# A change to a kernel

A Trainium2 kernel in Tile for eight cores. Each change is traced through the code before it is run; then its result is given, and at the end why.

## The inputs

From the reference program:

~~~python
kernel_name = 'mk_seq_postln_d1_jaxref_r8_83b021'
~~~

The reference program's inputs, by name, type and shape, before any split over the cores:

~~~text
L0_attn_embeddings: bfloat16 [8, 512, 128]
L0_attn_W_Q: bfloat16 [128, 128]
L0_attn_W_K: bfloat16 [128, 128]
L0_attn_W_V: bfloat16 [128, 128]
L0_ffn_gate_w: bfloat16 [128, 8]
L0_ffn_gate_b: bfloat16 [8]
L0_ffn_w1: bfloat16 [8, 128, 512]
L0_ffn_b1: bfloat16 [8, 512]
L0_ffn_w2: bfloat16 [8, 512, 128]
L0_ffn_b2: bfloat16 [8, 128]
L0_ffn_ln_g: bfloat16 [128]
L0_ffn_ln_b: bfloat16 [128]
~~~

## The kernel

This version passes the check below.

~~~python
import concourse.bass as bass
import concourse.tile as tile
from concourse import mybir
from concourse.libnrt import (
    PhysicalAddress,
    get_dma_mask_from_physical,
    logical_to_physical_core_id,
)
F32 = mybir.dt.float32
BF16 = mybir.dt.bfloat16
ALU = mybir.AluOpType
ACT = mybir.ActivationFunctionType
AX = mybir.AxisListType
ET = mybir.EngineType
NEG = -1.0e30
EPS = 1e-5
TEMP = 0.9
def input_shard_spec():
    return {"L0_attn_embeddings": (("core_a", "core_b", "hbm"), None, None)}
def _bcast(ap, parts):
    a = ap.unsqueeze(0)
    return a.broadcast_to([parts, *a.shape[1:]])
def kernel(tc, ins, outs):
    nc = tc.nc
    V, S, T, G = nc.vector, nc.scalar, nc.tensor, nc.gpsimd
    emb = ins["L0_attn_embeddings"]
    out = outs[0]
    scale = 1.0 / float(128.0) ** 0.5
    with (
        tc.sbuf_pool(name="const", bufs=1) as cp,
        tc.sbuf_pool(name="work", bufs=4) as wk,
        tc.sbuf_pool(name="hid", bufs=6) as hp,
        tc.psum_pool(name="ps", bufs=1) as ps,
    ):
        uid = [0]
        def bank(n):
            uid[0] += 1
            return ps.tile([128, 512], F32, name=f"b{uid[0]}", offset=2048 * n)
        def bankh(n):
            uid[0] += 1
            return ps.tile([128, 1024], BF16, name=f"b{uid[0]}", offset=2048 * n)
        def big(n):
            uid[0] += 1
            return ps.tile([128, 2, 512], F32, name=f"b{uid[0]}", offset=4096 * n)
        x_sb = cp.tile([128, 4, 128], BF16, name="x_sb")
        wq = cp.tile([128, 128], BF16, name="wq")
        wk_ = cp.tile([128, 128], BF16, name="wk")
        wva = cp.tile([128, 144], BF16, name="wva")
        gw = cp.tile([128, 8], BF16, name="gw")
        gb = cp.tile([128, 8], BF16, name="gb")
        w1 = cp.tile([128, 8, 512], BF16, name="w1")
        w1p = cp.tile([128, 8, 512], BF16, name="w1p")
        w2 = cp.tile([128, 8, 4, 128], BF16, name="w2")
        b2 = cp.tile([128, 2, 128], BF16, name="b2")
        lng = cp.tile([128, 128], BF16, name="lng")
        lnb = cp.tile([128, 128], BF16, name="lnb")
        w1d = ins["L0_ffn_w1"]
        w2d = ins["L0_ffn_w2"]
        def load_w1(es):
            nc.sync.dma_start(out=w1[:, es], in_=w1d[es].rearrange("e d f -> d e f"))
        def load_w2(es):
            nc.sync.dma_start(out=w2[:, es], in_=w2d[es].rearrange("e (p q) d -> p e q d", q=4))
        V.memset(b2[:], 0.0)
        x_pr = cp.tile([128, 2, 2, 128], BF16, name="x_pr")
        nc.sync.dma_start(out=x_pr[:], in_=emb[0].rearrange("(a p c) d -> p a c d", a=2, c=2))
        nc.sync.dma_start(out=wq[:], in_=ins["L0_attn_W_Q"][:, :])
        nc.sync.dma_start(out=wk_[:], in_=ins["L0_attn_W_K"][:, :])
        nc.sync.dma_start(out=wva[:, 0:128], in_=ins["L0_attn_W_V"][:, :])
        nc.sync.dma_start(out=gw[:], in_=ins["L0_ffn_gate_w"][:, :])
        nc.sync.dma_start(out=x_sb[:], in_=emb[0].rearrange("(c p) d -> p c d", p=128))
        load_w1(slice(0, 1))
        row = cp.tile([128, 8, 512], BF16, name="row")
        def load_row(es):
            nc.sync.dma_start(out=row[:, es], in_=_bcast(w1d[es, 127, :], 128))
        load_row(slice(0, 3))
        for es in (slice(1, 3), slice(3, 6)):
            if es.start > 1:
                load_row(es)
            load_w1(es)
            if es.start == 1:
                nc.sync.dma_start(out=gb[:], in_=_bcast(ins["L0_ffn_gate_b"][:], 128))
        load_w1(slice(6, 8))
        nc.sync.dma_start(out=w1p[127:128].rearrange("o e f -> o (e f)"),
                          in_=ins["L0_ffn_b1"][:, :].rearrange("e f -> (e f)").unsqueeze(0))
        load_w2(slice(0, 2))
        load_row(slice(6, 8))
        load_w2(slice(2, 4))
        load_w2(slice(4, 8))
        for k in range(2):
            nc.sync.dma_start(out=b2[8 * k:8 * k + 8, k], in_=ins["L0_ffn_b2"][:, :])
        nc.sync.dma_start(out=lnb[:], in_=_bcast(ins["L0_ffn_ln_b"][:], 128))
        nc.sync.dma_start(out=lng[:], in_=_bcast(ins["L0_ffn_ln_g"][:], 128))
        gath = [cp.tile([128, 7, 128], BF16, name=f"gath{c}") for c in range(4)]
        groups = [list(range(8))]
        with (
            tc.collective(replica_groups=groups, shared_outs=[g[:] for g in gath], sems=4) as cc,
            tc.manual_schedule(engines={ET.PE, ET.Activation, ET.DVE, ET.Pool}),
        ):
            recv = cc.sems
            negones = cp.tile([128, 128], BF16, name="negones")
            V.memset(negones[:], -1.0)
            ident = cp.tile([128, 128], BF16, name="ident")
            V.memset(ident[:], 0.0)
            dummy = cp.tile([128, 1], F32, name="dummy")
            V.memset(dummy[:], 0.0)
            S.activation(dummy[:], dummy[:], ACT.Exp)
            G.affine_select(out=ident[:], in_=ident[:], compare_op=ALU.not_equal, fill=1.0,
                            base=0, pattern=[[-1, 128]], channel_multiplier=1)
            wide = negones[:].unsqueeze(1).broadcast_to([128, 2, 128])
            wt = bank(7)
            def warm(k, wt=wt):
                for _ in range(k):
                    T.matmul(wt[:, 0:256].rearrange("p (a b) -> p a b", b=128), negones[:], wide)
            warm(8)
            maskq = cp.tile([128, 128], BF16, name="maskq")
            V.memset(maskq[:], 0.0)
            G.affine_select(out=maskq[:], in_=maskq[:], compare_op=ALU.is_ge, fill=NEG,
                            base=0, pattern=[[-1, 128]], channel_multiplier=1)
            epst = cp.tile([128, 1], F32, name="epst")
            V.memset(epst[:], EPS)
            pbs = cp.tile([128, 2, 128], BF16, name="pbs")
            V.memset(pbs[:], 0.0)
            ones = cp.tile([128, 128], BF16, name="ones")
            V.memset(ones[:], 1.0)
            mhalf = cp.tile([128, 1], F32, name="mhalf")
            V.memset(mhalf[:], -0.5)
            va = cp.tile([128, 4, 137], BF16, name="va")
            V.memset(va[:, :, 136:137], 1.0)
            x1b = cp.tile([128, 4, 128], BF16, name="x1b")
            V.memset(x1b[:, :, 127:128], 1.0)
            tieb = cp.tile([128, 8], F32, name="tieb")
            for e in range(8):
                V.memset(tieb[:, e:e + 1], -1e-6 * e)
            xt = cp.tile([128, 512], BF16, name="xt")
            qt = cp.tile([128, 512], BF16, name="qt")
            kt = cp.tile([128, 512], BF16, name="kt")
            for a in range(2):
                xt_ps = bankh(a)
                hs = slice(a * 256, a * 256 + 256)
                for b in range(2):
                    T.transpose(xt_ps[:, b * 128:(b + 1) * 128], x_pr[:, a, b, :], ident[:])
                (S.copy if a == 0 else V.tensor_copy)(
                    xt[:, hs].rearrange("d (p c) -> d p c", c=2), xt_ps[:, 0:256].rearrange("d (c p) -> d p c", c=2))
            warm(2)
            for a in range(2):
                hs = slice(a * 256, a * 256 + 256)
                q_ps = bank(2 + 2 * a)
                T.matmul(q_ps[:, 0:256], wq[:], xt[:, hs])
                S.activation(qt[:, hs], q_ps[:, 0:256], ACT.Copy, scale=scale)
                k_ps = bank(3 + 2 * a)
                T.matmul(k_ps[:, 0:256], wk_[:], xt[:, hs])
                V.tensor_copy(kt[:, hs], k_ps[:, 0:256])
            xe = cp.tile([128, 4, 136], F32, name="xe")
            G.tensor_copy(xe[:, :, 0:128], x_sb[:])
            sp = [None] * 4
            nm = [wk.tile([128, 1], F32, name="nm") for _ in range(4)]
            pq = [wk.tile([128, 512], BF16, name="pq") for _ in range(4)]
            pt = [wk.tile([128, 512], BF16, name="pt") for _ in range(4)]
            def s_mm(i, n):
                k = (i + 1) * 128
                sp[i] = bank(n)[:, 0:k]
                T.matmul(sp[i], qt[:, i * 128:(i + 1) * 128], kt[:, 0:k], start=True, stop=False)
                T.matmul(sp[i][:, k - 128:k], ident[:], maskq[:], start=False, stop=True)
                V.tensor_reduce(nm[i][:], sp[i], AX.X, ALU.max, negate=True)
            def exps(i):
                S.activation(pq[i][:, 0:(i + 1) * 128], sp[i], ACT.Exp, bias=nm[i][:])
            def p_t(i, n):
                tp = bankh(n)
                for j in range(i + 1):
                    js = slice(j * 128, (j + 1) * 128)
                    T.transpose(tp[:, js], pq[i][:, js], ident[:])
                return lambda: V.tensor_copy(pt[i][:, 0:(i + 1) * 128], tp[:, 0:(i + 1) * 128])
            w1q = w1p[:].rearrange("d e (p q) -> d e q p", q=4)
            wvt_ps = bankh(6)
            T.transpose(wvt_ps[:, 0:128], wva[:, 0:128], ident[:])
            wvt = cp.tile([128, 128], BF16, name="wvt")
            S.copy(wvt[:], wvt_ps[:, 0:128])
            G.tensor_copy(wva[:, 136:144], gw[:])
            s_mm(0, 0)
            exps(0)
            s_mm(1, 1)
            sm_ps = bank(6)
            T.matmul(sm_ps[:, 0:8], wvt[:], gw[:])
            T.matmul(sm_ps[:, 8:16], ones[:], gw[:])
            S.copy(wva[:, 128:136], sm_ps[:, 0:8])
            csgb = cp.tile([128, 16], F32, name="csgb")
            S.copy(csgb[:, 0:8], sm_ps[:, 8:16])
            def sub(e, eng=G):
                eng.tensor_tensor(w1p[0:127, e, :], w1[0:127, e, :], row[0:127, e, :], ALU.subtract)
            sub(0)
            exps(1)
            s_mm(2, 2)
            def vproj(a):
                v_ps = bank(6 + a)
                for b in range(2):
                    c = 2 * a + b
                    T.matmul(v_ps[:, b * 144:b * 144 + 144], xt[:, c * 128:(c + 1) * 128], wva[:])
                v3 = v_ps[:, 0:288].rearrange("p (b n) -> p b n", b=2)
                S.copy(va[:, 2 * a:2 * a + 2, 0:136], v3[:, :, 0:136])
                S.copy(xe[:, 2 * a:2 * a + 2, 128:136], v3[:, :, 136:144])
            vproj(0)
            cp0 = p_t(0, 4)
            cp0()
            s_mm(3, 3)
            exps(2)
            vproj(1)
            y = cp.tile([128, 4, 136], F32, name="y")
            mv = cp.tile([128, 4, 2], F32, name="mv")
            rstd = cp.tile([128, 4], F32, name="rstd")
            x1T = cp.tile([128, 4, 128], BF16, name="x1T")
            logit = cp.tile([128, 4, 8], F32, name="logit")
            m8 = cp.tile([128, 4, 8], F32, name="m8")
            p = cp.tile([128, 4, 8], F32, name="p")
            acc = cp.tile([128, 4, 128], F32, name="acc")
            xb = cp.tile([128, 4, 128], F32, name="xb")
            op = [None] * 4
            def pv(i, n):
                op[i] = bank(n)
                for j in range(i + 1):
                    T.matmul(op[i][:, 0:137], pt[i][:, j * 128:(j + 1) * 128], va[:, j, :],
                             start=(j == 0), stop=(j == i))
            def ln1(i):
                V.scalar_tensor_tensor(y[:, i, :], xe[:, i, :], op[i][:, 136:137], op[i][:, 0:136],
                                       ALU.mult, ALU.add)
                er2 = wk.tile([128, 1], F32, name="er2")
                V.tensor_scalar(er2[:], op[i][:, 136:137], EPS, op[i][:, 136:137], ALU.mult, ALU.mult)
                yield
                bs = wk.tile([128, 6], F32, name="bs")
                V.bn_stats(bs[:], y[:, i, 0:128])
                yield
                V.bn_aggr(mv[:, i, :], bs[:])
                yield
                ve = wk.tile([128, 1], F32, name="ve")
                V.tensor_scalar(ve[:], mv[:, i, 1:2], er2[:], None, ALU.add)
                G.tensor_tensor(rstd[:, i:i + 1], ve[:], mhalf[:], ALU.pow)
                yield
                V.tensor_scalar(x1b[:, i, 0:127], y[:, i, 0:127], mv[:, i, 0:1], rstd[:, i:i + 1],
                                ALU.subtract, ALU.mult)
                yield
            x1tp = {}
            def x1t_copy(i, copy):
                copy(x1T[:, i, :], x1tp[i][:, 0:128])
            def x1t_mm(i, n, copy):
                x1tp[i] = tp = bankh(n)
                T.transpose(tp[:, 0:128], x1b[:, i, :], ident[:])
                if copy is not None:
                    x1t_copy(i, copy)
            def gate(a, n0, n1):
                t2 = slice(2 * a, 2 * a + 2)
                sh = [128, 2, 8]
                cs = csgb[:, 0:8].unsqueeze(1).broadcast_to(sh)
                gbb = csgb[:, 8:16].unsqueeze(1).broadcast_to(sh)
                lg = logit[:, t2, :]
                V.tensor_tensor(lg, cs, mv[:, t2, 0:1].broadcast_to(sh), ALU.mult)
                yield
                V.tensor_tensor(lg, y[:, t2, 128:136], lg, ALU.subtract)
                yield
                V.tensor_tensor(lg, lg, rstd[:, t2].unsqueeze(2).broadcast_to(sh), ALU.mult)
                yield
                V.tensor_tensor(lg, lg, gbb, ALU.add)
                yield
                for i in (2 * a, 2 * a + 1):
                    V.max(m8[:, i, :], logit[:, i, :])
                yield
                nb = wk.tile([128, 2], F32, name="nb")
                V.tensor_tensor(nb[:], m8[:, t2, 0], m8[:, t2, 1], ALU.add)
                kp = wk.tile(sh, F32, name="kp")
                V.tensor_tensor(kp[:], lg, m8[:, t2, 1:2].broadcast_to(sh), ALU.is_ge)
                yield
                z = wk.tile(sh, F32, name="z")
                V.scalar_tensor_tensor(z[:], lg, 2.0, nb[:].unsqueeze(2).broadcast_to(sh), ALU.mult, ALU.subtract)
                if a:
                    yield
                th = wk.tile(sh, F32, name="th")
                S.activation(th[:], z[:], ACT.Tanh, scale=0.5 / TEMP)
                yield
                V.tensor_scalar(th[:], th[:], 0.5, 0.5, ALU.mult, ALU.add)
                yield
                V.tensor_tensor(p[:, t2, :], kp[:], th[:], ALU.mult)
                pb = pbs[:, a, :]
                V.tensor_tensor(pb[:, 0:16].rearrange("p (a e) -> p a e", a=2), kp[:], th[:], ALU.mult)
                yield
                tp = bankh(n0)
                T.transpose(tp[:, 0:128], pb, ident[:])
                pT = wk.tile([128, 128], BF16, name="pT")
                (V.tensor_copy if a == 0 else S.copy)(pT[:], tp[:, 0:128])
                yield
                bp = bank(n1)
                T.matmul(bp[:, 0:256], pT[:], b2[:].rearrange("k a d -> k (a d)"))
                bpv = bp[:, 0:256].rearrange("p (a d) -> p a d", a=2)
                if a == 0:
                    V.tensor_tensor(acc[:, t2, :], bpv, acc[:, t2, :], ALU.add)
                else:
                    S.copy(acc[:, t2, :], bpv)
                yield
            def resid(i):
                G.tensor_scalar(xb[:, i, :], y[:, i, 0:128], mv[:, i, 0:1], rstd[:, i:i + 1], ALU.subtract, ALU.mult)
                G.tensor_tensor(xb[:, i, :], xb[:, i, :], lnb[:], ALU.add)
            w1q = w1p[:].rearrange("d e (p q) -> d e q p", q=4)
            hps, hsb = {}, {}
            def ffn1(i, a, n):
                for b in range(2):
                    h_ps = bank(2 * n + b)
                    for f in range(4):
                        T.matmul(h_ps[:, f * 128:(f + 1) * 128], w1q[:, 2 * a + b, f, :], x1T[:, i, :])
                    h = hp.tile([128, 512], BF16, name="h")
                    S.activation(h[:], h_ps[:], ACT.Gelu)
                    hsb[i, a, b] = h
            yb = {}
            def ffn2(i, a, n, n2=None):
                y_ps = bank(n)
                yb[i, a] = ys = [y_ps[:, 0:128], y_ps[:, 128:256] if n2 is None else bank(n2)[:, 0:128]]
                for b in range(2):
                    e = 2 * a + b
                    h = hsb[i, a, b]
                    for f in range(4):
                        T.matmul(ys[b], h[:, f * 128:(f + 1) * 128], w2[:, e, f, :],
                                 start=(f == 0), stop=(f == 3))
            acc2 = cp.tile([128, 128], F32, name="acc2")
            def combine(i, a, g=None):
                for b in range(2):
                    e = 2 * a + b
                    dst = acc2[:] if i == 3 and b else acc[:, i, :]
                    if (e == 0 and i < 2) or (e == 1 and i == 3):
                        V.tensor_scalar(dst, yb[i, a][b], p[:, i, e:e + 1], None, ALU.mult)
                    else:
                        V.scalar_tensor_tensor(dst, yb[i, a][b], p[:, i, e:e + 1], dst, ALU.mult, ALU.add)
                    if b == 0 and g is not None:
                        go(g)
            def moments(src):
                bs = wk.tile([128, 6], F32, name="bs")
                V.bn_stats(bs[:], src)
                yield
                mv2 = wk.tile([128, 2], F32, name="mv2")
                V.bn_aggr(mv2[:], bs[:])
                yield
                return mv2
            def rsqrt(mv2):
                ve = wk.tile([128, 1], F32, name="ve")
                G.tensor_scalar(ve[:], mv2[:, 1:2], EPS, None, ALU.add)
                rs2 = wk.tile([128, 1], F32, name="rs2")
                G.tensor_tensor(rs2[:], ve[:], mhalf[:], ALU.pow)
                return rs2
            def finish(i):
                t = wk.tile([128, 128], F32, name="t")
                u = wk.tile([128, 128], F32, name="u")
                res = wk.tile([128, 128], BF16, name="res")
                if i < 3:
                    mv2 = yield from moments(acc[:, i, :])
                    rs2 = rsqrt(mv2)
                    V.scalar_tensor_tensor(u[:], acc[:, i, :], mv2[:, 0:1], lng[:], ALU.subtract, ALU.mult)
                    yield
                    V.scalar_tensor_tensor(t[:], u[:], rs2[:], xb[:, i, :], ALU.mult, ALU.add)
                    yield
                    mv3 = yield from moments(t[:])
                    rs3 = rsqrt(mv3)
                    yield
                    (V if i == 0 else G).tensor_scalar(res[:], t[:], mv3[:, 0:1], rs3[:], ALU.subtract, ALU.mult)
                else:
                    mv2 = yield from moments(acc[:, i, :])
                    sg = wk.tile([128, 1], F32, name="sg")
                    S.activation(sg[:], mv2[:, 1:2], ACT.Sqrt, bias=epst[:])
                    V.scalar_tensor_tensor(u[:], acc[:, i, :], mv2[:, 0:1], lng[:], ALU.subtract, ALU.mult)
                    e2 = wk.tile([128, 1], F32, name="e2")
                    V.tensor_scalar(e2[:], mv2[:, 1:2], EPS, EPS, ALU.add, ALU.mult)
                    V.scalar_tensor_tensor(t[:], xb[:, i, :], sg[:], u[:], ALU.mult, ALU.add)
                    mv3 = yield from moments(t[:])
                    sg3 = wk.tile([128, 1], F32, name="sg3")
                    S.activation(sg3[:], mv3[:, 1:2], ACT.Sqrt, bias=e2[:])
                    rs3 = wk.tile([128, 1], F32, name="rs3")
                    V.reciprocal(rs3[:], sg3[:])
                    V.tensor_scalar(res[:], t[:], mv3[:, 0:1], rs3[:], ALU.subtract, ALU.mult)
                ts = slice(i * 128, (i + 1) * 128)
                for arm in tc.SwitchCoreId([ET.Pool, ET.SP], n=256):
                    rank = arm.logical % 8
                    base = arm.logical - rank
                    if rank:
                        dst = logical_to_physical_core_id(base, arm.node_id_4)
                        pa = PhysicalAddress.from_phys(dst, node_id=arm.node_id_4)
                        cc.remote_dma(
                            gath[i][:, rank - 1], res[:], remote_sem=recv[i], pid=pa.pnc, routing_id=pa.rid,
                            dma_engine_mask=get_dma_mask_from_physical(arm.pa.phys, dst),
                        )
                    else:
                        cc.wait_entry_barrier(synchronizes=[gath[i][:]])
                        nc.sync.dma_start(out=out[0, ts], in_=res[:])
                        inc = sum(
                            get_dma_mask_from_physical(
                                logical_to_physical_core_id(base + k, arm.node_id_4), arm.pa.phys
                            ).bit_count()
                            for k in range(1, 8)
                        )
                        cc.wait_inc(recv[i], inc, acquire=[gath[i][:]])
                        nc.sync.dma_start(out=out[1:8, ts].rearrange("r p d -> p r d"), in_=gath[i][:])
                yield
            def run(*gens):
                live = list(gens)
                while live:
                    for g in list(live):
                        if next(g, g) is g:
                            live.remove(g)
            def some(queue, k):
                while queue and k:
                    if next(queue[0], queue) is queue:
                        queue.pop(0)
                    else:
                        k -= 1
            L = [ln1(i) for i in range(4)]
            def go(g, k=1):
                for _ in range(k):
                    next(g, None)
            exps(3)
            S.activation(dummy[:], dummy[:], ACT.Gelu)
            pv(0, 6)
            cp1 = p_t(1, 5)
            go(L[0], 2)
            cp1()
            cp2 = p_t(2, 4)
            pv(1, 7)
            cp3 = p_t(3, 5)
            go(L[0], 2)
            sub(1, V)
            go(L[1], 2)
            go(L[0])
            warm(4, bank(1))
            x1t_mm(0, 2, None)
            warm(4, bank(1))
            go(L[1], 2)
            x1t_copy(0, V.tensor_copy)
            ffn1(0, 0, 0)
            G.tensor_tensor(csgb[:, 8:16], gb[:], tieb[:], ALU.add)
            cp2()
            go(L[1])
            pv(2, 6)
            x1t_mm(1, 3, V.tensor_copy)
            ffn1(1, 0, 1)
            cp3()
            pv(3, 7)
            sub(2, V)
            for e in range(3, 6):
                sub(e)
            g0, g1 = gate(0, 4, 4), gate(1, 4, 4)
            go(g0)
            go(L[2])
            go(g0)
            go(L[2])
            go(g0)
            go(L[3])
            go(g0, 2)
            go(L[2])
            go(g0)
            go(L[3])
            ffn1(0, 1, 0)
            go(L[2])
            go(g0)
            go(L[3], 2)
            go(g1, 2)
            sub(6)
            sub(7)
            ffn2(0, 0, 5)
            go(g0, 2)
            combine(0, 0, g1)
            ffn1(1, 1, 1)
            ffn2(1, 0, 6)
            go(L[2])
            combine(1, 0, g1)
            ffn1(0, 2, 0)
            ffn2(0, 1, 7)
            go(g0)
            combine(0, 1, L[3])
            go(g1)
            ffn1(1, 2, 1)
            ffn2(1, 1, 5)
            x1t_mm(2, 4, V.tensor_copy)
            combine(1, 1, g1)
            go(g1)
            ffn1(0, 3, 0)
            go(g1)
            ffn2(0, 2, 6)
            go(g0)
            combine(0, 2, g1)
            ffn1(1, 3, 1)
            ffn2(1, 2, 7)
            x1t_mm(3, 4, V.tensor_copy)
            combine(1, 2, g1)
            for i in range(4):
                resid(i)
            F = [finish(i) for i in range(4)]
            ffn1(2, 0, 0)
            ffn2(0, 3, 5)
            go(g1)
            combine(0, 3)
            ffn1(2, 1, 1)
            ffn2(1, 3, 6)
            go(g1)
            go(F[0])
            combine(1, 3, F[0])
            ffn1(2, 2, 0)
            ffn2(2, 0, 7)
            go(F[0])
            go(F[1])
            combine(2, 0, F[1])
            ffn1(2, 3, 1)
            ffn2(2, 1, 5)
            go(F[0])
            go(F[1])
            combine(2, 1, F[0])
            ffn1(3, 0, 0)
            ffn2(2, 2, 6)
            go(F[0])
            go(F[1])
            combine(2, 2, F[1])
            go(F[0])
            ffn1(3, 1, 1)
            ffn2(2, 3, 7)
            go(F[1], 2)
            combine(2, 3, F[0])
            ffn1(3, 2, 0)
            ffn2(3, 0, 5)
            go(F[2])
            combine(3, 0, F[2])
            go(F[2])
            ffn1(3, 3, 1)
            S.activation(dummy[:], dummy[:], ACT.Sqrt)
            ffn2(3, 1, 6)
            go(F[1])
            combine(3, 1)
            ffn2(3, 2, 7)
            combine(3, 2, F[2])
            ffn2(3, 3, 5, 4)
            combine(3, 3, F[2])
            V.tensor_tensor(acc[:, 3, :], acc[:, 3, :], acc2[:], ALU.add)
            go(F[3])
            go(F[2], 2)
            go(F[3], 2)
            go(F[2], 9)
            go(F[3], 20)
~~~

## The check

Each version is built for the chip and then run in the instruction-level simulator with its race detector on. The run must end, and the outputs must be finite and agree with the reference within bounds. A version can fail by a data race, a semaphore race, a deadlock, NaN or inf, wrong values, a read of memory that it has not written, or a refusal by the build. The simulator fills memory that was never written with NaN and refuses most reads of bytes that still belong to an earlier tile. Tile gives a tile its slot at its first write; tiles of one tag take their slots in the order in which the code first writes them, while other ready work may be reordered; a deadlock over slots is found when the kernel is built. The race detector takes semaphore waits and drains, with what follows from them, as order. Queue order serves between TensorE's matmuls and transposes, except in the row-tile case below; on another engine it does not order a compute instruction's write after an earlier compute instruction's read, whatever the distance. It also counts as data races, when nothing orders them, two engines on one PSUM bank and 32-partition quadrant, reads included; two matmuls from different row tiles of one tiling mode into one bank and quadrant; and two Pool instructions in which different Q7 cores both read or both write the same 16 partitions, the cores being counted from each operand's start partition. A wait on an engine's compute instruction covers its earlier compute instructions. Most reads of SBUF or PSUM bytes last written under another tensor's name are refused, padding included.

## Change 1, to the kernel above

~~~diff
--- before.py
+++ after.py
@@ -72,13 +72,12 @@
         row = cp.tile([128, 8, 512], BF16, name="row")
         def load_row(es):
             nc.sync.dma_start(out=row[:, es], in_=_bcast(w1d[es, 127, :], 128))
+        nc.sync.dma_start(out=gb[:], in_=_bcast(ins["L0_ffn_gate_b"][:], 128))
         load_row(slice(0, 3))
         for es in (slice(1, 3), slice(3, 6)):
             if es.start > 1:
                 load_row(es)
             load_w1(es)
-            if es.start == 1:
-                nc.sync.dma_start(out=gb[:], in_=_bcast(ins["L0_ffn_gate_b"][:], 128))
         load_w1(slice(6, 8))
         nc.sync.dma_start(out=w1p[127:128].rearrange("o e f -> o (e f)"),
                           in_=ins["L0_ffn_b1"][:, :].rearrange("e f -> (e f)").unsqueeze(0))
@@ -187,6 +186,7 @@
             S.copy(csgb[:, 0:8], sm_ps[:, 8:16])
             def sub(e, eng=G):
                 eng.tensor_tensor(w1p[0:127, e, :], w1[0:127, e, :], row[0:127, e, :], ALU.subtract)
+            G.tensor_tensor(csgb[:, 8:16], gb[:], tieb[:], ALU.add)
             sub(0)
             exps(1)
             s_mm(2, 2)
@@ -298,8 +298,8 @@
                 G.tensor_tensor(xb[:, i, :], xb[:, i, :], lnb[:], ALU.add)
             w1q = w1p[:].rearrange("d e (p q) -> d e q p", q=4)
             hps, hsb = {}, {}
-            def ffn1(i, a, n):
-                for b in range(2):
+            def ffn1(i, a, n, bs=(0, 1)):
+                for b in bs:
                     h_ps = bank(2 * n + b)
                     for f in range(4):
                         T.matmul(h_ps[:, f * 128:(f + 1) * 128], w1q[:, 2 * a + b, f, :], x1T[:, i, :])
@@ -424,46 +424,50 @@
             go(L[0])
             warm(4, bank(1))
             x1t_mm(0, 2, None)
-            warm(4, bank(1))
-            go(L[1], 2)
+            warm(3, bank(1))
+            go(L[1])
+            sub(2)
+            go(L[1])
             x1t_copy(0, V.tensor_copy)
-            ffn1(0, 0, 0)
-            G.tensor_tensor(csgb[:, 8:16], gb[:], tieb[:], ALU.add)
+            ffn1(0, 0, 0, (0,))
+            g0, g1 = gate(0, 4, 4), gate(1, 4, 4)
+            go(g0)
             cp2()
+            go(g0)
             go(L[1])
+            x1t_mm(1, 3, None)
+            ffn1(0, 0, 0, (1,))
             pv(2, 6)
-            x1t_mm(1, 3, V.tensor_copy)
+            go(g0)
+            x1t_copy(1, V.tensor_copy)
             ffn1(1, 0, 1)
-            cp3()
-            pv(3, 7)
-            sub(2, V)
             for e in range(3, 6):
                 sub(e)
-            g0, g1 = gate(0, 4, 4), gate(1, 4, 4)
+            go(g0)
+            cp3()
             go(g0)
             go(L[2])
-            go(g0)
-            go(L[2])
-            go(g0)
-            go(L[3])
             go(g0, 2)
-            go(L[2])
-            go(g0)
-            go(L[3])
+            pv(3, 7)
             ffn1(0, 1, 0)
             go(L[2])
-            go(g0)
-            go(L[3], 2)
-            go(g1, 2)
-            sub(6)
-            sub(7)
+            go(L[3])
+            go(L[2])
+            go(L[3])
+            go(L[2])
+            go(L[3])
+            go(g0)
+            go(L[3])
             ffn2(0, 0, 5)
-            go(g0, 2)
+            go(g0)
+            go(g1)
             combine(0, 0, g1)
             ffn1(1, 1, 1)
             ffn2(1, 0, 6)
             go(L[2])
             combine(1, 0, g1)
+            sub(6)
+            sub(7, V)
             ffn1(0, 2, 0)
             ffn2(0, 1, 7)
             go(g0)
~~~

### Trace

1. The diff, hunk by hunk.
 - The `gb` DMA moves ahead of `load_row(slice(0, 3))`. It touches `gb` only.
 - The Pool add into `csgb[:, 8:16]` moves up, ahead of `sub(0)`.
 - `ffn1` gains `bs=(0, 1)`, so one expert half can be issued alone. Banks are `2*n+b`.
 - In the main sequence, `warm` drops from 4 to 3 and `sub(2)` moves to Pool. `ffn1(0, 0, 0)` is split, `x1t_mm(1, 3, None)` is separated from its copy, and `g0, g1` are created earlier. The `go` calls on `g0`, `g1`, `L[2]`, `L[3]` and the calls `cp3`, `pv(3,7)`, `sub(6)`, `sub(7, V)` are all reordered. Banks 0 to 7, `logit`, `w1p` and `acc` are involved.

2. Does the early `csgb[:, 8:16]` add read bytes not yet written? `gb` is filled by its DMA in the prologue, and `tieb` by eight `V.memset(tieb[:, e:e + 1], ...)` lines above. Both writers come earlier in the code under the same names, so Tile orders the read after them. `S.copy(csgb[:, 0:8], ...)` writes a disjoint range. The first reader of 8:16 is gate step 4, much later. Closed by `V.memset(tieb...)` and the moved DMA line.

3. Does any PSUM bank get a new tile while the old one still has a read to come?
 - Bank 0: `ffn1(0,0,0,(0,))` follows `exps(0)`, the last reader of `sp[0]`.
 - Bank 1: `sp[1]` is read by `exps(1)`. Then come the two warm tiles, and then h for e=1.
 - Bank 2: `sp[2]` is read by `exps(2)`, then `x1tp[0]` is read by `x1t_copy(0, V.tensor_copy)`. `ffn1(1,0,1)` takes the bank after that copy in the code.
 - Bank 3: `sp[3]` is read by `exps(3)`, then `x1tp[1]` is read by `x1t_copy(1, V.tensor_copy)`, which stands just before `ffn1(1, 0, 1)`.
 - Bank 6: `pv(2,6)` comes after `L[0]` step 1, the last read of `op[0]`.
 - Bank 7: `pv(3,7)` comes after `L[1]` step 1.
 - Bank 4: the cp2 tile is read by `cp2()` before the gate first uses the bank.
 - Bank 5: the cp3 tile is read by `cp3()` before `ffn2(0,0,5)`.
 No tile is read after its bank's successor is written.

4. Are the `w1p` experts subtracted before use? e=0 is `sub(0)` and e=1 is `sub(1, V)`. e=2 is the new Pool `sub(2)`, ahead of `ffn1(0,1,0)`, and e=3..5 come from the loop ahead of it too. e=6 and 7 are written by `sub(6)` and `sub(7, V)` after `combine(1,0,g1)`, and their first reader is `ffn1(0, 3, 0)`, further down. VectorE and GpSimd both may read and write these SBUF tiles. Closed.

5. Do the `L` generators reach their steps in time? `ln1` has five yields. `L[1]` runs 1,2 then 3, then 4 (after `sub(2)`), and 5 just before `x1t_mm(1, 3, None)`. `L[2]` runs 1 (after cp3), 2, 3, 4, and 5 at the unchanged `go(L[2])`, before `x1t_mm(2,4,...)`. `L[3]` runs 1, 2, 3, 4, and 5 at `combine(0, 1, L[3])`. `pv(3,7)` precedes its step 1. All match what their readers need.

6. Is `g0` given enough steps, with inputs present? For a=0 the yields are: mult, subtract, rstd, gbb, max, nb/kp, z+Tanh, affine, p/pb, transpose, bias matmul. That is 11.
 - The new calls are 1 (after the half `ffn1`), 2 (after `cp2()`), 3 (after `pv(2,6)`), 4, 5, 6-7, 8 and 9 (after `ffn2(0,0,5)`).
 - The unchanged tail gives 10 after `ffn2(0,1,7)` and 11 after `ffn2(0,2,6)`.
 - Step 1 needs `mv[:,1]` from `L[1]` step 3, and step 3 needs `rstd[:,1]` from `L[1]` step 4. Both are issued earlier.
 `p` for e=0 is ready (step 9) before `combine(0,0,g1)`. The total of 11 is exact.

7. Is `g1` given enough steps? With a=1 the line `if a: yield` adds one, so the yields are: mult 1, subtract 2, rstd 3, gbb 4, max 5, nb/kp 6, z 7, Tanh 8, affine 9, p/pb 10, transpose 11, and the matmul with `S.copy(acc[:, t2, :], bpv)` 12.
 - Before the change: `go(g1, 2)` gives 2, `combine(0,0,g1)` 3, `combine(1,0,g1)` 4, `go(g1)` 5, `combine(1,1,g1)` 6, `go` 7, `go` 8, `combine(0,2,g1)` 9, `combine(1,2,g1)` 10, then `go` after `ffn2(0,3,5)` 11 and `go` after `ffn2(1,3,6)` 12. The old code reaches 12 exactly.
 - After the change: `go(g1, 2)` is removed and one `go(g1)` added, giving 1. The rest then gives `combine(0,0,g1)` 2, `combine(1,0,g1)` 3, `go` 4, `combine(1,1,g1)` 5, `go` 6, `go` 7, `combine(0,2,g1)` 8, `combine(1,2,g1)` 9, `go` 10, `go` 11.
 `combine` calls `go(g)` only at b == 0, so once each. No later line names `g1`. Step 12 never executes.

8. What does the missing step 12 leave unwritten? `S.copy(acc[:, t2, :], bpv)` with t2 = 2:4 is the only seed of `acc[:, 2, :]` and `acc[:, 3, :]`. In `combine(2, 0, F[1])` the first trip has e=0, i=2. The test `(e == 0 and i < 2) or (e == 1 and i == 3)` is false, so `V.scalar_tensor_tensor(dst, ..., dst, ALU.mult, ALU.add)` reads `acc[:, 2, :]`. Earlier writes to `acc` cover indices 0 and 1 only, and no memset covers it. Those bytes were never written. `combine(3, 0, F[2])` does the same for index 3. Meanwhile `p[:, 2:4]` is written at step 10, before `combine(2,0)`, so that operand is sound.

9. Weighing. Steps 2 to 6 close. Step 8 holds on every schedule, because the missing instruction is simply not emitted. The first visible event is a VectorE read of SBUF bytes in `acc[:, 2, :]` that nothing wrote. The NaN fill would carry into rows 256 to 511 of the output if the read itself were let through. The forecast is a failure by an unwritten read, with NaN as its other face.

Verdict before the run: it reads memory that it has not written, or goes out of bounds (chance of passing: 3 in 100).

### Result

The version read memory that it had not written, or went out of bounds.

~~~text
concourse.bass_interp.WorkerFailure: Worker process crashed during simulation: 1 (exit code 1), 2 (exit code 1), 3 (exit code 1), 4 (exit code 1), 5 (exit code 1), 6 (exit code 1), 7 (exit code 1), 8 (exit code 1)
Worker 1 raised RuntimeError: Attempt to read data for sbuf tensor acc_288 (id: 60) accessed memory that's uninitialized
(The other workers' errors are in this exception's `raised`, and on stderr.)
~~~

## Trying a fix

Step 8 found it from step 7's count: each worker refuses an unwritten read, and worker 1 names tensor acc_288, the `acc` tile whose seed for indices 2 and 3 is `g1`'s unissued step 12. The repair must supply that twelfth step before `combine(2, 0, F[1])`.

~~~diff
--- before.py
+++ after.py
@@ -461,5 +461,5 @@
             ffn2(0, 0, 5)
             go(g0)
-            go(g1)
+            go(g1, 2)
             combine(0, 0, g1)
             ffn1(1, 1, 1)
~~~

With `go(g1, 2)` the count is 2, then 3 at `combine(0, 0, g1)`, and every later step returns to its old place, with 12 before `combine(2, 0, F[1])`. Steps 1 and 2 read `y` and `mv`, which three steps of `L[2]` and `L[3]` already wrote; step 3 finds `rstd` from the fourth. Bank 4 keeps its old order for `g1`. A second fault among the reordered calls remains possible but none appears in the recount. Chance of passing: 93 in 100.

The patched version passed the check.

The run confirms that one more advance of `g1` suffices in the simulator; the patched version was not run on a chip. It cures the fault by emitting the seed, adds no wait beyond the kernel's own, and gives up no other part of the change, whose hunks no run tested alone. "each worker refuses an unwritten read" overreads: all eight exited, but only worker 1's error is printed.

## Why change 1 failed

The deciding rule is Python's own, read from the code: the instructions after a generator's last reached yield are never issued, so Tile has no write to order the later read behind. Before the change, `go(g1, 2)` and the ten later advances brought `g1` to its twelfth step, and `S.copy(acc[:, t2, :], bpv)` was issued. By the code a chip would be harmed too: the gated `b2` term is missing and leftover SBUF contents are added. That was not run.

The trace in hindsight. Steps 7 and 8 decided it and hold. In the patched version `g1` makes 12 advances of 12, and `g0` still makes 11 of 11. The result settles that the unwritten read stops the run before any NaN can reach an output. The bank, `w1p` and `csgb` checks in steps 2 to 4 are supported further by the pass of the patched version, in the simulator only.

To carry over. When a change reshuffles hand-advanced generators, count each generator's advances against its yields, including conditional yields, and check what any step left unreached would have written.
